# A change to a kernel

A Trainium2 kernel in raw Bass. Each change is traced through the code before it is run; then its result is given, and at the end why.

## The inputs

The reference program's inputs, by name, type and shape:

~~~text
x: float32 [3125, 256]
src: int32 [50000]
dst: int32 [50000]
L0_gnn_W1_l: float32 [256, 256]
L0_gnn_W1_r: float32 [256, 256]
L0_gnn_b1: float32 [256]
L0_gnn_W2_l: float32 [256, 256]
L0_gnn_W2_r: float32 [256, 256]
L0_gnn_b2: float32 [256]
L0_ffn_router_w: float32 [8, 256]
L0_ffn_w1: float32 [8, 256, 256]
L0_ffn_b1: float32 [8, 256]
L0_ffn_w2: float32 [8, 256, 256]
L0_ffn_b2: float32 [8, 256]
~~~

## The kernel

This version passes the check below. Parts that the changes do not touch are left out, as marked.

~~~python
from contextlib import ExitStack
import concourse.bass as bass
from concourse import mybir
F32 = mybir.dt.float32
F16 = mybir.dt.float16
I32 = mybir.dt.int32
U32 = mybir.dt.uint32
ALU = mybir.AluOpType
ACT = mybir.ActivationFunctionType
AX = mybir.AxisListType
RMAX = bass.bass_isa.ReduceOp.max
P = 128
EPS = 1e-5
EXPONENT_AT = 23
def build(nc, x, src, dst, w1l, w1r, b1, w2l, w2r, b2, router_w, ew1, eb1, ew2, eb2, out):
    N, D = x.shape
    E = src.shape[0]
    KD = D // P
    NT = -(-N // P)
    LAST = N - (NT - 1) * P
    WD = 4
    KEYS = NT * WD
    GW = 8
    HALF = 4
    TILE_GROUPS = P // (GW * WD)
    NW = -(-N // (GW * WD)) * GW
    NGROUP = NW // GW
    WPP = 112
    NG = NW // WPP
    PARTS = ((0, 4), (4, NG))
    RUN = 125
    FIRSTS = 4
    CHUNK = FIRSTS * RUN
    NCH = E // CHUNK
    ALL_COLS = 400
    ALL_ROWS = E // ALL_COLS
    AC = NT * P
    NE = router_w.shape[0]
    TOPK = 2
    BATCH = 4
    FIRST_OF = (0, 4, 8, 12, 16, 20, 23)
    NB = len(FIRST_OF)
    IN_BATCH = [b - a for a, b in zip(FIRST_OF, FIRST_OF[1:] + (NT,))]
    KEPT = 2 * BATCH
    LAST_AT = (NB - 1) * BATCH + IN_BATCH[-1] - 1
    SUMS = 4
    REGION = N + P + (-(N + P)) % 16
    MAX_TILES = (TOPK * N) // P + NE
    MIN_TILES = (TOPK * N) // P
    XW = D + 8
    COEF, CHOSEN, NODE_ID = D, D + TOPK, D + 2 * TOPK
    ACC_ROWS = (NT + 1) * P
    ACC_PARTS = 5
    assert N % ACC_PARTS == 0
    MIN_PAIRS = (TOPK * N) // P // 2
    NTAB = MAX_TILES + 6
    assert NCH <= P and NCH * CHUNK == E and ALL_ROWS <= P and ALL_ROWS * ALL_COLS == E
    assert max(IN_BATCH) <= BATCH and FIRST_OF[-1] + BATCH <= NB * BATCH
    assert NW == NG * WPP and N <= NW * WD <= AC and KEYS <= P and GW == 2 * HALF and HALF * P == 512
    with ExitStack() as ctx:
        def sb(name, shape, dt):
            return ctx.enter_context(nc.sbuf_tensor(name, shape, dt))
        def sem(name):
            return ctx.enter_context(nc.semaphore(name))
        bank = [ctx.enter_context(nc.psum_tensor(f"bank{i}", [P, 512], F32)) for i in range(4, 8)]
        counts_ps = ctx.enter_context(nc.psum_tensor("counts_ps", [P, 4, 512], F32))
        z1_dram = nc.dram_tensor("z1_dram", (NT * P, D), F32, kind="Internal").ap()
        z2_dram = nc.dram_tensor("z2_dram", (NT * P, D), F32, kind="Internal").ap()
        y2_dram = nc.dram_tensor("y2_dram", (NT * P, 2 * D), F16, kind="Internal").ap()
        acc_dram = nc.dram_tensor("acc_dram", (ACC_ROWS, D), F32, kind="Internal").ap()
        xs_dram = nc.dram_tensor("xs_dram", (NE * REGION + P, XW), F32, kind="Internal").ap()
# ... lines 72 to 106 left out
        STEP = 4
        STEPS = ALL_COLS // STEP
# ... lines 109 to 113 left out
        def early(shape, dt, parts=P):
            n = 1 if dt is F16 else 2
            for d in shape:
                n *= d
            a = adj_flat[0:parts, used[0]:used[0] + n].bitcast(dt)
            used[0] += n + n % 2
            assert used[0] <= NT * AC - AC
            return a.rearrange("p (a b) -> p a b", b=shape[1]) if len(shape) == 2 else a
# ... lines 122 to 153 left out
        def later(shape, dt, flat=onehots, used=oh_used):
            n = 1
            for d in shape:
                n *= d
            a = flat[:, used[0]:used[0] + 2 * n].bitcast(dt)
            used[0] += 2 * n
            if len(shape) == 2:
                a = a.rearrange("p (a b) -> p a b", b=shape[1])
            if len(shape) == 3:
                a = a.rearrange("p (a b c) -> p a b c", b=shape[1], c=shape[2])
            return a
        def later_h(shape):
            n = shape[0] if len(shape) == 1 else shape[0] * shape[1]
            a = onehots[:, oh_used[0]:oh_used[0] + n]
            oh_used[0] += n + n % 2
            return a if len(shape) == 1 else a.rearrange("p (a b) -> p a b", b=shape[1])
        tok = ([w_flat[:, k * XW:(k + 1) * XW] for k in range(2 * KD - 1)] + [lo_t[:, 0:2 * XW].bitcast(F32)]
               + [later([XW], F32) for _ in range(KEPT - 2 * KD)])
        pad_t = biases[:, 0:XW]
# ... lines 173 to 188 left out
        before = later_h([BATCH + 1, NE])
# ... lines 190 to 199 left out
        FREE_TILES = 2 * KD * D // P
        ew1_sb, ew2_sb, eb_sb = (adj[:, n * NE:(n + 1) * NE, 0:2 * KD * D].bitcast(F32) for n in range(3))
        assert 3 * NE <= NT and KD == 2
        def ew(of, e, k):
            return of[:, bass.ds(e, 1), k * D:(k + 1) * D].rearrange("p a n -> p (a n)")
        moe_used = [2 * KD * D]
        def expert(shape, dt):
            n = 2
            for d in shape:
                n *= d
            if moe_used[0] % AC == 0:
                moe_used[0] += 2 * KD * D
            if moe_used[0] // AC != (moe_used[0] + n - 1) // AC:
                moe_used[0] = (moe_used[0] // AC + 1) * AC + 2 * KD * D
            assert moe_used[0] % AC + n <= AC
            return later(shape, dt, adj_flat, moe_used)
        xe = [expert([XW], F32) for _ in range(2)]
        xe_t = [expert([D], F32) for _ in range(2)]
        hb = [expert([D], F32) for _ in range(2)]
        ge = [expert([D], F32) for _ in range(2)]
        ge_t = [expert([D], F32) for _ in range(2)]
        ye = [expert([D], F32) for _ in range(2)]
        ysum = [expert([D], F32) for _ in range(2)]
        ids = [expert([1], U32) for _ in range(2)]
        cof = [expert([1], F32) for _ in range(2)]
        match = [expert([TOPK], F32) for _ in range(2)]
        row_meta = expert([NTAB, XW - D], F32)
        cnt = expert([NE], F32)
        end_i = expert([NE], I32)
        nt_i = expert([NE], I32)
# ... lines 230 to 237 left out
        tab_ef = expert([NTAB], F32)
        tab_ei = expert([NTAB // 2], I32)
        tab_fi = expert([NTAB], I32)
        tab_ri = expert([NTAB], I32)
        npair_i = expert([2], I32)
        names = ["edges_in", "x_in", "w_in", "consts", "iota", "first_ge", "firsts", "chunk_ix", "start_ix",
# ... lines 244 to 247 left out
                 "masks", "prefix", "slots", "flag_out", "all_in", "all_free", "all_keys", "all_onehot",
                 "all_counted", "all_window", "all_kept", "all_done", "deg_eq", "deg_counted", "all_degrees",
                 "held", "pool_held", "pool_step", "z1_in", "table", "ends", "padded", "zeros", "meta_in",
                 "ew_in", "xe_tr", "xe_t_in", "hid", "hb_in", "ge_in", "ge_tr", "ge_t_in", "ye_ps", "ye_in", "ye_taken",
                 "added", "out_done"]
        S = {n: sem(n) for n in names}
        NQ = 5
        y2_in = [sem(f"y2_in{c}") for c in range(NQ)]
        chain = sem("dve_chain")
        chunk_in = [sem(f"chunk_in{q}") for q in range(2)]
        run_in = [sem(f"run_in{q}") for q in range(2)]
        scattered = [sem(f"scattered{q}") for q in range(2)]
        xe_in = [sem(f"xe_in{h}") for h in range(2)]
        ye_out = [sem(f"ye_out{h}") for h in range(2)]
        block = ctx.enter_context(nc.Block())
        runs_src = src[0:E].rearrange("(p c) -> p c", c=RUN)
        runs_dst = dst[0:E].rearrange("(p c) -> p c", c=RUN)
        chunks = dst.rearrange("(p c) -> p c", c=CHUNK)
        runs_of_dst = dst.rearrange("(p c) -> p c", c=RUN)
        def tile_rows(ap, t):
            return ap[bass.ds(t * P, P), :]
        def pad_experts(engine, of):
            engine.wait_ge(S["ends"], 1)
            engine.wait_ge(S["zeros"], 1)
            for e in of:
                end = engine.value_load(end_i[0:1, e:e + 1], min_val=e * REGION, max_val=e * REGION + N)
                engine.dma_start(xs_dram[bass.ds(end, P), :], pad_t).then_inc(S["padded"], 16)
        def copy_out(engine, parts):
            engine.wait_ge(S["added"], 1)
            for c in parts:
                at = slice(c * (N // ACC_PARTS), (c + 1) * (N // ACC_PARTS))
                engine.dma_start(out[at, :], acc_dram[at, :]).then_inc(S["out_done"], 16)
        @block.sync
        def _(sp):
# ... lines 282 to 334 left out
            def node_tile(t):
                sp.wait_ge(S["zx_taken"], t + 1)
                sp.dma_start(zi[:, :], tile_rows(z2_dram, t + 1)).then_inc(S["z_in"], 16)
                sp.dma_start(xt[:, :], tile_rows(x, t + 1)).then_inc(S["x_in"], 16)
                sp.wait_ge(S["u_ready"], t + 1)
                sp.dma_start(tile_rows(acc_dram, t), uo).then_inc(S["u_out"], 16)
            with sp.Fori(0, FREE_TILES) as t:
                node_tile(t)
            with sp.Fori(0, NE) as e:
                node_tile(e + FREE_TILES)
                sp.wait_ge(S["agg"], NT + FREE_TILES)
                for to, w_e in ((ew1_sb, ew1), (ew2_sb, ew2)):
                    sp.dma_start(to[:, bass.ds(e, 1), :].rearrange("p a (k n) -> p (a k) n", n=D),
                                 w_e[bass.ds(e, 1), :, :].rearrange("a (k p) n -> p (a k) n", p=P)
                                 ).then_inc(S["ew_in"], 16)
                for n, b_e in enumerate((eb1, eb2)):
                    sp.dma_start(ew(eb_sb, e, n), b_e[bass.ds(e, 1), :].to_broadcast((P, D))).then_inc(S["ew_in"], 16)
            with sp.Fori(FREE_TILES + NE, NT - 2) as t:
                node_tile(t)
# ... lines 354 to 356 left out
            for t in range(NT - 2, NT):
                sp.wait_ge(S["u_ready"], t + 1)
                sp.dma_start(acc_dram[t * P:(t + 1) * P, :], uo).then_inc(S["u_out"], 16)
            pad_experts(sp, range(0, NE // 2))
            sp.wait_ge(S["table"], 1)
            pairs = sp.value_load(npair_i[0:1, 0:1], min_val=MIN_PAIRS, max_val=(MAX_TILES + 1) // 2)
            def rows_of_pair(i):
                return [sp.value_load(tab_ri[0:1, bass.ds(i * 2 + h, 1)], min_val=0, max_val=NE * REGION)
                        for h in range(2)]
            def load_pair(i, rows_at=None):
                for h, row in enumerate(rows_at or rows_of_pair(i)):
                    sp.dma_start(xe[h], xs_dram[bass.ds(row, P), :]).then_inc(xe_in[h], 16)
            first_rows = rows_of_pair(0)
            sp.wait_ge(S["padded"], 16 * NE)
            sp.wait_ge(ye_out[1], 16)
            for q in range(2):
                sp.wait_ge(scattered[q], 16 * TOPK * len(range(q, NT, 2)))
            load_pair(0, first_rows)
            sp.wait_ge(S["xe_tr"], 1)
            sp.wait_ge(S["meta_in"], 2)
            load_pair(1)
            with sp.Fori(0, pairs) as i:
                sp.wait_ge(S["xe_tr"], i + 2)
                sp.wait_ge(S["meta_in"], i * 2 + 4)
                load_pair(i + 2)
            copy_out(sp, range(0, 3))
            sp.wait_ge(S["out_done"], 16 * ACC_PARTS)
        @block.gpsimd
        def _(pool):
            g = nc.gpsimd
            g.iota(wstart, [[WD, NW]], base=0, channel_multiplier=0).then_inc(S["iota"], 1)
            g.iota(wlo_i, [[WD * WPP, NG]], base=0, channel_multiplier=WD).then_inc(S["iota"], 1)
            g.iota(iota_4[:, :, :], [[1, P], [0, HALF]], base=1, channel_multiplier=0,
                   allow_small_or_imprecise_dtypes=True).then_inc(S["iota"], 1)
            pool.wait_ge(S["consts"], 1)
            g.affine_select(out=ident[:, :], in_=ident[:, :], compare_op=ALU.not_equal, fill=1.0, base=0,
                            pattern=[[-1, P]], channel_multiplier=1).then_inc(S["iota"], 1)
            pool.wait_ge(S["chunk_ix"], 1)
            for part, (lo, hi) in enumerate(PARTS):
                for k in range(lo, hi):
# ... lines 397 to 399 left out
            for part, (lo, hi) in enumerate(PARTS):
                pool.wait_ge(S["start_ix"], part + 1)
                for k in range(lo, hi):
                    for r, v in ((run_d, runs_dst), (run_s, runs_src)):
                        g.indirect_dma_start(r[:, k, :], None, v,
                                             bass.IndirectOffsetOnAxis(ap=start_u[:, k:k + 1], axis=1)
                                             ).then_inc(run_in[part], 16)
            pool.wait_ge(S["flag_in"], len(PARTS))
            g.partition_all_reduce(flag_all[:, :], flag[:, :], P, RMAX).then_inc(S["flag_all"], 1)
            with pool.Fori(0, NT) as t:
# ... lines 410 to 412 left out
                g.tensor_tensor(stat[:, 13:14], stat[:, 8:9], stat[:, 12:13], ALU.mult).then_inc(S["rstd_in"], 1)
            pool.wait_ge(S["agg"], 1)
            g.iota(iota_ei, [[1, NE]], base=0, channel_multiplier=0).then_inc(S["iota"], 1)
            g.iota(iota_j, [[1, NTAB]], base=0, channel_multiplier=0).then_inc(S["iota"], 1)
            pool.wait_ge(S["tri_in"], 1)
            g.affine_select(out=node[:, LAST_AT:LAST_AT + 1], in_=node[:, LAST_AT:LAST_AT + 1], compare_op=ALU.is_ge, fill=0.0,
                            base=LAST - 1, pattern=[[0, 1]], channel_multiplier=-1).then_inc(S["iota"], 1)
            g.iota(meta[:, :, NODE_ID - D:NODE_ID - D + 1], [[P, NB * BATCH], [0, 1]], base=0, channel_multiplier=1,
                   allow_small_or_imprecise_dtypes=True).then_inc(S["iota"], 1)
            g.affine_select(out=tri, in_=tri, compare_op=ALU.is_gt, fill=0.0, base=0,
                            pattern=[[1, P]], channel_multiplier=-1).then_inc(S["iota"], 1)
            def root(t):
                pool.wait_ge(S["var_in"], t + NT + 1)
                g.tensor_tensor(stat[:, 8:9], stat[:, 9:10], stat[:, 10:11], ALU.pow).then_inc(S["rstd_in"], 1)
            def scatter(t, j, rows=P):
                pool.wait_ge(S["slots"], j + 1)
                pool.sem_inc(S["pool_held"], 1)
                for k in range(TOPK):
                    g.indirect_dma_start(xs_dram, bass.IndirectOffsetOnAxis(
                        ap=slots[0:rows, t * TOPK + k:t * TOPK + k + 1], axis=0),
                        tok[t % KEPT][0:rows, :], None).then_inc(scattered[t % 2], 16)
                if t > 0:
                    pool.wait_ge(scattered[(t - 1) % 2], ((t - 1) // 2 + 1) * (16 * TOPK))
                    pool.sem_inc(S["tok_free"], 1)
            pool.wait_ge(S["zeros"], 1)
            pool.dma_start(acc_dram[NT * P:, :], pad_t[:, 0:D]).then_inc(ye_out[0], 16)
            pool.dma_start(xs_dram[NE * REGION:, :], pad_t).then_inc(ye_out[1], 16)
            pool.sem_inc(S["tok_free"], KEPT)
            to_scatter = [(t0 + q, j) for j, t0 in enumerate(FIRST_OF) for q in range(IN_BATCH[j])]
            for t in range(NT):
# ... lines 443 to 445 left out
            for t, j in to_scatter[NT - BATCH - 1:]:
                scatter(t, j, LAST if t == NT - 1 else P)
            pool.wait_ge(S["table"], 1)
            pool.wait_ge(S["u_out"], 16 * NT)
            pairs = pool.value_load(npair_i[0:1, 0:1], min_val=MIN_PAIRS, max_val=(MAX_TILES + 1) // 2)
            with pool.Fori(0, pairs) as i:
                for h in range(2):
                    first = pool.value_load(tab_fi[0:1, bass.ds(i * 2 + h, 1)], min_val=0, max_val=MAX_TILES)
                    pool.wait_ge(ye_out[0], (first + 1) // 2 * 16 + 16)
                    pool.wait_ge(ye_out[1], first // 2 * 16 + 16)
                    pool.wait_ge(S["ye_in"], i * 2 + h + 3)
                    pool.sem_inc(S["pool_held"], 1)
                    g.indirect_dma_start(acc_dram, bass.IndirectOffsetOnAxis(ap=ids[h], axis=0), ye[h], None,
                                         compute_op=ALU.add).then_inc(ye_out[h], 16)
            for h in range(2):
                pool.wait_ge(ye_out[h], pairs * 16 + 16)
            pool.sem_inc(S["added"], 1)
        def group_onehots(dve, group, slot):
            dve.wait_ge(S["counted"], group - 1)
            group_onehots_now(group, slot)
        def group_onehots_now(group, slot):
            for oh, n, of in ((oh_src, P, lo_t), (oh_key, KEYS, key_t)):
                last = nc.vector.tensor_tensor(
                    oh[0:RUN, slot, :].rearrange("p (g k w) -> p g k w", g=2, w=HALF),
                    iota_4[0:RUN, 0:n, :].rearrange("p (g k) w -> p g k w", g=1).to_broadcast((RUN, 2, n, HALF)),
                    of[0:RUN, bass.ds(group * GW, GW)].rearrange("p (g a w) -> p g a w", g=2, a=1
                                                                 ).to_broadcast((RUN, 2, n, HALF)), ALU.is_equal)
            last.then_inc(S["onehot"], 1)
        def group_counts(pe, group, slot):
            pe.wait_ge(S["onehot"], group + 1)
            for g in range(2):
                stat_g = oh_src[0:RUN, slot, g * HALF * P:(g + 1) * HALF * P].rearrange("p (k w) -> p k w", w=HALF)
                mov_g = oh_key[0:RUN, slot, g * HALF * KEYS:(g + 1) * HALF * KEYS].rearrange("p (k w) -> p k w", w=HALF)
                for h in range(HALF):
                    last = nc.tensor.matmul(counts_ps[:, 2 * slot + g, h * P:h * P + KEYS],
                                            stat_g[:, :, h:h + 1].rearrange("p k a -> p (k a)"),
                                            mov_g[:, :, h:h + 1].rearrange("p k a -> p (k a)"), start=True, stop=True)
            last.then_inc(S["counted"], 1)
        def group_keep(act, group, slot):
            act.wait_ge(S["counted"], group + 1)
            nc.scalar.activation(
                adj[:, :, bass.ds(group * GW * WD, GW * WD)].rearrange("p b (h d) -> p b h d", d=WD),
                counts_ps[:, 2 * slot:2 * slot + 2, :].rearrange("p g (w c) -> p (g w) c", w=HALF)[:, :, 0:KEYS]
                .rearrange("p h (b d) -> p b h d", d=WD),
                ACT.Copy).then_inc(S["adj_in"], 1)
        @block.vector
        def _(dve):
# ... lines 493 to 495 left out
            def link(ins):
                count[0] += 1
                ins.then_inc(chain, 1)
                dve.wait_ge(chain, base[0] + count[0])
# ... lines 500 to 577 left out
            def stats(t):
                dve.wait_ge(S["x_in"], 16 * (t + 1))
                link(v.bn_stats(stat[:, 0:6], xt[:, :]))
                dve.sem_inc(S["held"], 1)
                link(v.bn_aggr(stat[:, 6:8], stat[:, 0:6]))
                v.tensor_scalar(stat[:, 12:13], stat[:, 6:7], -1.0, None, ALU.mult)
                v.tensor_scalar(stat[:, 9:10], stat[:, 7:8], EPS, None, ALU.add).then_inc(S["var_in"], 1)
            def split_y(t, out_, scale, bias=None):
                dve.wait_ge(S["hi_in"], t + 1)
                last = v.scalar_tensor_tensor(out_[0], bank[1][:, 0:D], scale, out_[1], ALU.mult, ALU.subtract)
                if bias is not None:
                    last = v.tensor_tensor(zt[:, :], bank[1][:, D:2 * D], bias, ALU.add)
                last.then_inc(S["yz_in"], 1)
            def yrow(t):
                return (y[:, bass.ds(t, 1), 0:D].rearrange("p a n -> p (a n)"),
                        y[:, bass.ds(t, 1), D:2 * D].rearrange("p a n -> p (a n)"))
# ... lines 594 to 597 left out
            def phase1(t, first=False, groups=TILE_GROUPS):
                stats(t)
                for q in range(groups):
                    group = t * TILE_GROUPS + q
                    if first and q < 2:
                        group_onehots_now(group, q % 2)
                    else:
                        group_onehots(dve, group, q % 2)
                    if q == min(2, groups - 1) and not first:
                        split_y(t - 1, yrow(t - 1), s1)
# ... lines 608 to 630 left out
                def then(ins, at=0):
                    n[0] += 1
                    ins.then_inc(S["all_keys"], 1)
                    dve.wait_ge(S["all_keys"], at + n[0])
# ... lines 635 to 656 left out
                    dve.sem_inc(S["held"], 1)
# ... lines 658 to 672 left out
            def phase2(t, s):
                dve.wait_ge(S["z_in"], 16 * (t + 1))
                link(v.tensor_tensor(zi[:, :], zi[:, :], b1b[:, :], ALU.add))
                dve.wait_ge(S["agg"], t + 1)
                d = rdeg1[:, bass.ds(t, 1)]
                link(v.scalar_tensor_tensor(zi[:, :], counts_ps[:, s, 0:D], d, zi[:, :], ALU.mult, ALU.add))
                dve.wait_ge(S["nrm_tr"], t + NT)
                v.scalar_tensor_tensor(nrm[:, :], counts_ps[:, s, D:2 * D], d, zi[:, :], ALU.mult, ALU.add
                                       ).then_inc(S["h_in"], 1)
            def phase2_split(t, first=False):
                if first:
                    dve.wait_ge(S["z_out"], 16 * NT)
                else:
                    dve.wait_ge(S["y2_out"], 32 * t)
                split_y(t + NT, (yo[:, 0:D], yo[:, D:2 * D]), s2, b2b[:, :])
# ... lines 688 to 737 left out
                dve.sem_inc(S["held"], 1)
# ... lines 739 to 748 left out
            def each(a, n):
                return a.rearrange("p (t a) -> p t a", a=1).to_broadcast((P, a.shape[1], n))
# ... lines 751 to 755 left out
                dve.sem_inc(S["held"], 1)
# ... lines 757 to 833 left out
            of_pair = tab_ef.rearrange("p (i h) -> p i h", h=2)
            v.scalar_tensor_tensor(tab_ei, of_pair[:, :, 1:2].rearrange("p i h -> p (i h)"), float(NE),
                                   of_pair[:, :, 0:1].rearrange("p i h -> p (i h)"), ALU.mult, ALU.add)
            link(v.tensor_scalar(npair_i[:, 1:2], total, 1.0, None, ALU.add))
            v.tensor_scalar(npair_i[:, 0:1], npair_i[:, 1:2], 1, None, ALU.logical_shift_right).then_inc(S["table"], 1)
            dve.wait_ge(S["ew_in"], 16 * 4 * NE)
            dve.wait_ge(S["table"], 1)
            pairs = dve.value_load(npair_i[0:1, 0:1], min_val=MIN_PAIRS, max_val=(MAX_TILES + 1) // 2)
            def experts_of(i):
                both_of = dve.value_load(tab_ei[0:1, bass.ds(i, 1)], min_val=0, max_val=NE * NE - 1)
                return both_of % NE, both_of // NE
            def hidden(i, es):
                for h in range(2):
                    dve.wait_ge(S["hid"], i * 2 + h + 1)
                    v.tensor_tensor(hb[h], counts_ps[:, 2 + h, 0:D], ew(eb_sb, es[h], 0), ALU.add
                                    ).then_inc(S["hb_in"], 1)
            def keep_meta(i):
                for h in range(2):
                    dve.wait_ge(xe_in[h], i * 16 + 16)
                    v.tensor_copy(row_meta[:, bass.ds(i * 2 + h, 1), :].rearrange("p t c -> p (t c)"), xe[h][:, D:XW]
                                  ).then_inc(S["meta_in"], 1)
            def meta_of(i, h, lo, hi):
                return row_meta[:, bass.ds(i * 2 + h, 1), lo - D:hi - D].rearrange("p t c -> p (t c)")
            def result(i, es, first=False):
                dve.wait_ge(S["meta_in"], i * 2 + 2)
                for h in range(2):
                    link(v.scalar_tensor_tensor(match[h], meta_of(i, h, CHOSEN, NODE_ID), tab_ef[:, bass.ds(i * 2 + h, 1)],
                                                meta_of(i, h, COEF, CHOSEN), ALU.is_equal, ALU.mult))
                    link(v.tensor_reduce(cof[h], match[h], AX.X, ALU.add))
                for h in range(2):
                    dve.wait_ge(S["ye_ps"], i * 2 + h + 1)
                    link(v.tensor_tensor(ysum[h], bank[2 + h][:, 0:D], ew(eb_sb, es[h], 1), ALU.add))
                    dve.sem_inc(S["ye_taken"], 1)
                    if not first:
                        dve.wait_ge(ye_out[h], i * 16 + 16)
                    v.tensor_copy(ids[h], meta_of(i, h, NODE_ID, NODE_ID + 1))
                    v.tensor_scalar(ye[h], ysum[h], cof[h], None, ALU.mult).then_inc(S["ye_in"], 1)
            dve.sem_inc(S["ye_in"], 2)
            dve.sem_inc(S["ye_taken"], 2)
            keep_meta(0)
            hidden(0, experts_of(0))
            keep_meta(1)
            hidden(1, experts_of(1))
            result(0, experts_of(0), True)
            per = 6
            with dve.Fori(1, pairs) as i:
                start = count[0]
                base[0] = (i - 1) * per
                keep_meta(i + 1)
                hidden(i + 1, experts_of(i + 1))
                result(i, experts_of(i))
                assert count[0] - start == per
        @block.tensor
        def _(pe):
            te = nc.tensor
# ... lines 889 to 915 left out
            def transposes(t):
                for k in range(KD):
                    last = te.transpose(bank[0][:, k * P:(k + 1) * P], nrm[:, k * P:(k + 1) * P], ident[:, :])
                last.then_inc(S["nrm_tr"], 1)
            def project_half(t, k, first=False, layer1=False):
                if k == 0:
                    pe.wait_ge(S["nrm_t_in"], t + 1)
                    if not first:
                        pe.wait_ge(S["yz_in"], t)
                        if layer1:
                            pe.wait_ge(S["z1_in"], t)
                last = te.matmul(bank[1][:, :], nrm_t[:, k * P:(k + 1) * P], w[:, k, :],
                                 start=(k == 0), stop=(k == KD - 1))
                if k == KD - 1:
                    last.then_inc(S["projected"], 1)
            def project(t, layer1=False):
                for k in range(KD):
                    project_half(t, k, False, layer1)
            def counts(group, slot, fresh):
                if fresh:
                    pe.wait_ge(S["scaled"], 1)
                else:
                    pe.wait_ge(S["adj_in"], group - 1)
                group_counts(pe, group, slot)
            def phase1(t, first=False, groups=TILE_GROUPS):
                for q in range(groups):
                    counts(t * TILE_GROUPS + q, q % 2, first and q < 2)
                    if q == 1:
                        pe.wait_ge(S["normed"], t + 1)
                        if not first:
                            pe.wait_ge(S["nrm_t_in"], t)
                        transposes(t)
                    if q >= 2:
                        project_half(t, q - 2, first, True)
                if groups == 2:
                    project(t, True)
# ... lines 952 to 955 left out
            def aggregate(t, s, mid=None, ready=None, between={}, sums=counts_ps):
                for b in range(NT):
                    if ready is not None:
                        ready(b)
                    if mid is not None and b == NT // 3:
                        mid()
                    if b in between:
                        between[b]()
                    last = te.matmul(sums[:, s, :], adj[:, b, bass.ds(t * P, P)], y[:, b, :],
                                     start=(b == 0), stop=(b == NT - 1))
                last.then_inc(S["agg"], 1)
            def last_tile_in(b):
                if b == NT - 1:
                    pe.wait_ge(S["yz_in"], NT)
                    pe.wait_ge(S["z1_in"], NT)
            def phase2(t, s, fresh=False, first=False):
                if not fresh:
                    pe.wait_ge(S["h_in"], t - 1)
                def mid():
                    pe.wait_ge(S["h_in"], t)
                    pe.wait_ge(S["nrm_t_in"], t + NT - 1)
                    transposes(t + NT - 1)
                aggregate(t, s, None if first else mid, ready=last_tile_in if fresh and first else None)
                if not first:
                    project(t + NT - 1)
# ... lines 981 to 1015 left out
            def turn_token(t):
                pe.wait_ge(S["normed"], t + 1 + NT)
                pe.wait_ge(S["nrm_t_in"], t + 2 * NT)
                for c in range(KD):
                    last = te.transpose(bank[0][:, c * P:(c + 1) * P], tok[t % KEPT][:, c * P:(c + 1) * P], ident[:, :])
                last.then_inc(S["nrm_tr"], 1)
            def score(t):
                j = max(n for n in range(NB) if FIRST_OF[n] <= t)
                q = t - FIRST_OF[j]
                pe.wait_ge(S["nrm_t_in"], t + 1 + 2 * NT)
                if q == 0 and j > 0:
                    pe.wait_ge(S["logits_in"], j)
                for c in range(KD):
                    last = te.matmul(bank[1][:, q * NE:(q + 1) * NE], nrm_t[:, c * P:(c + 1) * P], rw_t[:, c, :],
                                     start=(c == 0), stop=(c == KD - 1))
                last.then_inc(S["logits"], 1)
            def prefix(j):
                pe.wait_ge(S["masks"], j + 1)
                te.matmul(bank[3][:, 0:BATCH * NE], tri, both.rearrange("p t e -> p (t e)"), start=True, stop=False)
                te.matmul(bank[3][:, 0:BATCH * NE], ones_h, before[:, 0:BATCH, :].rearrange("p t e -> p (t e)"),
                          start=False, stop=True)
                te.matmul(bank[3][:, BATCH * NE:(BATCH + 1) * NE], ones_h,
                          before[:, BATCH:, :].rearrange("p t e -> p (t e)"), start=True, stop=True
                          ).then_inc(S["prefix"], 1)
            def first_reads(b):
                if b % (NT // NQ) == 0:
                    pe.wait_ge(y2_in[b // (NT // NQ)], 16)
# ... lines 1043 to 1060 left out
            prefix(NB - 1)
            def turn_rows(i):
                for h in range(2):
                    pe.wait_ge(xe_in[h], i * 16 + 16)
                    for k in range(KD):
                        last = te.transpose(counts_ps[:, h, k * P:(k + 1) * P], xe[h][:, k * P:(k + 1) * P], ident[:, :])
                last.then_inc(S["xe_tr"], 1)
            pe.wait_ge(S["table"], 1)
            pairs = pe.value_load(npair_i[0:1, 0:1], min_val=MIN_PAIRS, max_val=(MAX_TILES + 1) // 2)
            turn_rows(0)
            pe.wait_ge(S["ew_in"], 16 * 4 * NE)
            def experts_of(i):
                both_of = pe.value_load(tab_ei[0:1, bass.ds(i, 1)], min_val=0, max_val=NE * NE - 1)
                return both_of % NE, both_of // NE
            def hidden(i, es):
                for h in range(2):
                    pe.wait_ge(S["xe_t_in"], i * 2 + h + 1)
                    for k in range(KD):
                        last = te.matmul(counts_ps[:, 2 + h, 0:D], xe_t[h][:, k * P:(k + 1) * P], ew(ew1_sb, es[h], k),
                                         start=(k == 0), stop=(k == KD - 1))
                    last.then_inc(S["hid"], 1)
            def turn_hidden(i):
                for h in range(2):
                    pe.wait_ge(S["ge_in"], i * 2 + h + 1)
                    for k in range(KD):
                        last = te.transpose(bank[h][:, k * P:(k + 1) * P], ge[h][:, k * P:(k + 1) * P], ident[:, :])
                    last.then_inc(S["ge_tr"], 1)
            def result(i, es):
                for h in range(2):
                    pe.wait_ge(S["ge_t_in"], i * 2 + h + 1)
                    pe.wait_ge(S["ye_taken"], i * 2 + h + 1)
                    for k in range(KD):
                        last = te.matmul(bank[2 + h][:, 0:D], ge_t[h][:, k * P:(k + 1) * P], ew(ew2_sb, es[h], k),
                                         start=(k == 0), stop=(k == KD - 1))
                    last.then_inc(S["ye_ps"], 1)
            hidden(0, experts_of(0))
            turn_rows(1)
            turn_hidden(0)
            hidden(1, experts_of(1))
            with pe.Fori(0, pairs) as i:
                result(i, experts_of(i))
                turn_rows(i + 2)
                es = experts_of(i + 2)
                turn_hidden(i + 1)
                hidden(i + 2, es)
        @block.scalar
        def _(act):
            a = nc.scalar
# ... lines 1109 to 1112 left out
            def turn(t, func):
                act.wait_ge(S["nrm_tr"], t + 1)
                act.wait_ge(S["projected"], t)
                a.activation(nrm_t[:, :], bank[0][:, 0:D], func).then_inc(S["nrm_t_in"], 1)
            def high(t, to, scale):
                act.wait_ge(S["projected"], t + 1)
                a.activation(to, bank[1][:, 0:D], ACT.Copy, scale=scale).then_inc(S["hi_in"], 1)
            def phase1(t, first=False, groups=TILE_GROUPS):
                for q in range(groups):
                    if q == 0:
# ... lines 1123 to 1146 left out
            with act.If(act.value_load(flag_i[0:1, 0:1], min_val=0, max_val=1) == 1):
# ... lines 1148 to 1154 left out
                act.sem_inc(S["all_done"], 1)
            def phase2(t, first=False):
                turn(t + NT, ACT.Relu)
                if not first:
                    act.wait_ge(S["y2_out"], 32 * t)
                high(t + NT, yo[:, D:2 * D], scl_i[:, 9:10].bitcast(F32))
# ... lines 1161 to 1163 left out
            def phase3(t):
                act.wait_ge(S["nrm_tr"], t + 1 + 2 * NT)
                a.activation(nrm_t[:, :], bank[0][:, 0:D], ACT.Copy).then_inc(S["nrm_t_in"], 1)
            def powers(j):
                act.wait_ge(S["top"], j + 1)
                a.activation(ex, less, ACT.Exp).then_inc(S["expd"], 1)
# ... lines 1170 to 1173 left out
                    powers(max(n for n in range(NB) if FIRST_OF[n] <= t))
            pad_experts(act, range(NE // 2, NE))
            act.wait_ge(S["table"], 1)
            pairs = act.value_load(npair_i[0:1, 0:1], min_val=MIN_PAIRS, max_val=(MAX_TILES + 1) // 2)
            def turn_rows():
                for h in range(2):
                    a.activation(xe_t[h], counts_ps[:, h, 0:D], ACT.Copy).then_inc(S["xe_t_in"], 1)
            a.activation(scl[:, 14:15], scl[:, 8:9], ACT.Gelu)
            def gelu(i):
                for h in range(2):
                    act.wait_ge(S["hb_in"], i * 2 + h + 1)
                    a.activation(ge[h], hb[h], ACT.Gelu).then_inc(S["ge_in"], 1)
            act.wait_ge(S["xe_tr"], 1)
            turn_rows()
            gelu(0)
            act.wait_ge(S["xe_tr"], 2)
            turn_rows()
            with act.Fori(0, pairs) as i:
                for h in range(2):
                    act.wait_ge(S["ge_tr"], i * 2 + h + 1)
                    a.activation(ge_t[h], bank[h][:, 0:D], ACT.Copy).then_inc(S["ge_t_in"], 1)
                gelu(i + 1)
                act.wait_ge(S["xe_tr"], i + 3)
                turn_rows()
            copy_out(act, range(3, ACC_PARTS))
_INS = ["x", "src", "dst", "L0_gnn_W1_l", "L0_gnn_W1_r", "L0_gnn_b1", "L0_gnn_W2_l", "L0_gnn_W2_r", "L0_gnn_b2",
        "L0_ffn_router_w", "L0_ffn_w1", "L0_ffn_b1", "L0_ffn_w2", "L0_ffn_b2"]
def kernel(**inputs):
# ... lines 1202 to 1207 left out
    for name in _INS:
        a = _np.ascontiguousarray(inputs[name])
        arrays[f"in_{name}"] = a
        args.append(nc.dram_tensor(f"in_{name}", a.shape, _mybir.dt.from_np(a.dtype), kind="ExternalInput").ap())
    out = nc.dram_tensor("out_0", arrays["in_x"].shape, F32, kind="ExternalOutput").ap()
# ... lines 1213 to 1217 left out
~~~

## The check

Each version is built for the chip and then run in the instruction-level simulator with its race detector on. The run must end, and the outputs must be finite and agree with the reference within bounds. A version can fail by a data race, a semaphore race, a deadlock, NaN or inf, wrong values, a read of memory that it has not written, or a refusal by the build. The simulator fills memory that was never written with NaN and refuses most reads of bytes that still belong to an earlier tile. The race detector takes semaphore waits and drains, with what follows from them, as order. Queue order serves between TensorE's matmuls and transposes, except in the row-tile case below; on another engine it does not order a compute instruction's write after an earlier compute instruction's read, whatever the distance. It also counts as data races, when nothing orders them, two engines on one PSUM bank and 32-partition quadrant, reads included; two matmuls from different row tiles of one tiling mode into one bank and quadrant; and two Pool instructions in which different Q7 cores both read or both write the same 16 partitions, the cores being counted from each operand's start partition. A wait on an engine's compute instruction covers its earlier compute instructions. Most reads of SBUF or PSUM bytes last written under another tensor's name are refused, padding included.

## Change 1, to the kernel above

~~~diff
--- before.py
+++ after.py
@@ -52,7 +52,9 @@
     ACC_ROWS = (NT + 1) * P
     ACC_PARTS = 5
     assert N % ACC_PARTS == 0
-    MIN_PAIRS = (TOPK * N) // P // 2
+    MIN_QUADS = (TOPK * N) // P // 4
+    MAX_QUADS = (MAX_TILES + 3) // 4
+    assert 4 * MAX_QUADS + 4 <= MAX_TILES + 6
     NTAB = MAX_TILES + 6
     assert NCH <= P and NCH * CHUNK == E and ALL_ROWS <= P and ALL_ROWS * ALL_COLS == E
     assert max(IN_BATCH) <= BATCH and FIRST_OF[-1] + BATCH <= NB * BATCH
@@ -218,12 +220,12 @@
         hb = [expert([D], F32) for _ in range(2)]
         ge = [expert([D], F32) for _ in range(2)]
         ge_t = [expert([D], F32) for _ in range(2)]
-        ye = [expert([D], F32) for _ in range(2)]
+        ye = [[expert([D], F32) for _ in range(2)] for _ in range(2)]
         ysum = [expert([D], F32) for _ in range(2)]
-        ids = [expert([1], U32) for _ in range(2)]
-        cof = [expert([1], F32) for _ in range(2)]
+        ids = [[expert([1], U32) for _ in range(2)] for _ in range(2)]
         match = [expert([TOPK], F32) for _ in range(2)]
-        row_meta = expert([NTAB, XW - D], F32)
+        tab_c = expert([NTAB], F32)
+        tab_id = expert([NTAB], F32)
         cnt = expert([NE], F32)
         end_i = expert([NE], I32)
         nt_i = expert([NE], I32)
@@ -248,8 +250,8 @@
                  "masks", "prefix", "slots", "flag_out", "all_in", "all_free", "all_keys", "all_onehot",
                  "all_counted", "all_window", "all_kept", "all_done", "deg_eq", "deg_counted", "all_degrees",
                  "held", "pool_held", "pool_step", "z1_in", "table", "ends", "padded", "zeros", "meta_in",
-                 "ew_in", "xe_tr", "xe_t_in", "hid", "hb_in", "ge_in", "ge_tr", "ge_t_in", "ye_ps", "ye_in", "ye_taken",
-                 "added", "out_done"]
+                 "ew_in", "xe_tr", "xe_t_in", "hid", "hb_in", "ge_in", "ge_tr", "ge_t_in", "ye_ps", "ye_in",
+                 "added", "out_done", "ysum_in"]
         S = {n: sem(n) for n in names}
         NQ = 5
         y2_in = [sem(f"y2_in{c}") for c in range(NQ)]
@@ -258,7 +260,7 @@
         run_in = [sem(f"run_in{q}") for q in range(2)]
         scattered = [sem(f"scattered{q}") for q in range(2)]
         xe_in = [sem(f"xe_in{h}") for h in range(2)]
-        ye_out = [sem(f"ye_out{h}") for h in range(2)]
+        ye_out = [[sem(f"ye_out{s}{h}") for h in range(2)] for s in range(2)]
         block = ctx.enter_context(nc.Block())
         runs_src = src[0:E].rearrange("(p c) -> p c", c=RUN)
         runs_dst = dst[0:E].rearrange("(p c) -> p c", c=RUN)
@@ -359,7 +361,7 @@
                 sp.dma_start(acc_dram[t * P:(t + 1) * P, :], uo).then_inc(S["u_out"], 16)
             pad_experts(sp, range(0, NE // 2))
             sp.wait_ge(S["table"], 1)
-            pairs = sp.value_load(npair_i[0:1, 0:1], min_val=MIN_PAIRS, max_val=(MAX_TILES + 1) // 2)
+            quads = sp.value_load(npair_i[0:1, 0:1], min_val=MIN_QUADS, max_val=MAX_QUADS)
             def rows_of_pair(i):
                 return [sp.value_load(tab_ri[0:1, bass.ds(i * 2 + h, 1)], min_val=0, max_val=NE * REGION)
                         for h in range(2)]
@@ -368,17 +370,21 @@
                     sp.dma_start(xe[h], xs_dram[bass.ds(row, P), :]).then_inc(xe_in[h], 16)
             first_rows = rows_of_pair(0)
             sp.wait_ge(S["padded"], 16 * NE)
-            sp.wait_ge(ye_out[1], 16)
+            for h in range(2):
+                sp.wait_ge(ye_out[1][h], 16)
             for q in range(2):
                 sp.wait_ge(scattered[q], 16 * TOPK * len(range(q, NT, 2)))
             load_pair(0, first_rows)
             sp.wait_ge(S["xe_tr"], 1)
             sp.wait_ge(S["meta_in"], 2)
             load_pair(1)
-            with sp.Fori(0, pairs) as i:
-                sp.wait_ge(S["xe_tr"], i + 2)
-                sp.wait_ge(S["meta_in"], i * 2 + 4)
-                load_pair(i + 2)
+            with sp.Fori(0, quads) as n:
+                for s in range(2):
+                    sp.wait_ge(S["xe_tr"], n * 2 + (s + 2))
+                    sp.sem_inc(S["held"], 1)
+                    sp.wait_ge(S["meta_in"], n * 4 + (2 * s + 4))
+                    sp.sem_inc(S["held"], 1)
+                    load_pair(n * 2 + (s + 2))
             copy_out(sp, range(0, 3))
             sp.wait_ge(S["out_done"], 16 * ACC_PARTS)
         @block.gpsimd
@@ -435,8 +441,10 @@
                     pool.wait_ge(scattered[(t - 1) % 2], ((t - 1) // 2 + 1) * (16 * TOPK))
                     pool.sem_inc(S["tok_free"], 1)
             pool.wait_ge(S["zeros"], 1)
-            pool.dma_start(acc_dram[NT * P:, :], pad_t[:, 0:D]).then_inc(ye_out[0], 16)
-            pool.dma_start(xs_dram[NE * REGION:, :], pad_t).then_inc(ye_out[1], 16)
+            for h in range(2):
+                half = slice(h * (P // 2), (h + 1) * (P // 2))
+                pool.dma_start(acc_dram[NT * P:, :][half, :], pad_t[half, 0:D]).then_inc(ye_out[0][h], 16)
+                pool.dma_start(xs_dram[NE * REGION:, :][half, :], pad_t[half, :]).then_inc(ye_out[1][h], 16)
             pool.sem_inc(S["tok_free"], KEPT)
             to_scatter = [(t0 + q, j) for j, t0 in enumerate(FIRST_OF) for q in range(IN_BATCH[j])]
             for t in range(NT):
@@ -447,18 +455,20 @@
                 scatter(t, j, LAST if t == NT - 1 else P)
             pool.wait_ge(S["table"], 1)
             pool.wait_ge(S["u_out"], 16 * NT)
-            pairs = pool.value_load(npair_i[0:1, 0:1], min_val=MIN_PAIRS, max_val=(MAX_TILES + 1) // 2)
-            with pool.Fori(0, pairs) as i:
-                for h in range(2):
-                    first = pool.value_load(tab_fi[0:1, bass.ds(i * 2 + h, 1)], min_val=0, max_val=MAX_TILES)
-                    pool.wait_ge(ye_out[0], (first + 1) // 2 * 16 + 16)
-                    pool.wait_ge(ye_out[1], first // 2 * 16 + 16)
-                    pool.wait_ge(S["ye_in"], i * 2 + h + 3)
-                    pool.sem_inc(S["pool_held"], 1)
-                    g.indirect_dma_start(acc_dram, bass.IndirectOffsetOnAxis(ap=ids[h], axis=0), ye[h], None,
-                                         compute_op=ALU.add).then_inc(ye_out[h], 16)
-            for h in range(2):
-                pool.wait_ge(ye_out[h], pairs * 16 + 16)
+            quads = pool.value_load(npair_i[0:1, 0:1], min_val=MIN_QUADS, max_val=MAX_QUADS)
+            with pool.Fori(0, quads) as n:
+                for s in range(2):
+                    for h in range(2):
+                        j = n * 4 + (2 * s + h)
+                        first = pool.value_load(tab_fi[0:1, bass.ds(j, 1)], min_val=0, max_val=MAX_TILES)
+                        for q in range(4):
+                            pool.wait_ge(ye_out[q // 2][q % 2], (first + (3 - q)) // 4 * 16 + 16)
+                        pool.wait_ge(S["ye_in"], n * 4 + (2 * s + h + 3))
+                        pool.sem_inc(S["pool_held"], 1)
+                        g.indirect_dma_start(acc_dram, bass.IndirectOffsetOnAxis(ap=ids[s][h], axis=0), ye[s][h], None,
+                                             compute_op=ALU.add).then_inc(ye_out[s][h], 16)
+            for q in range(4):
+                pool.wait_ge(ye_out[q // 2][q % 2], quads * 16 + 16)
             pool.sem_inc(S["added"], 1)
         def group_onehots(dve, group, slot):
             dve.wait_ge(S["counted"], group - 1)
@@ -834,11 +844,11 @@
             of_pair = tab_ef.rearrange("p (i h) -> p i h", h=2)
             v.scalar_tensor_tensor(tab_ei, of_pair[:, :, 1:2].rearrange("p i h -> p (i h)"), float(NE),
                                    of_pair[:, :, 0:1].rearrange("p i h -> p (i h)"), ALU.mult, ALU.add)
-            link(v.tensor_scalar(npair_i[:, 1:2], total, 1.0, None, ALU.add))
-            v.tensor_scalar(npair_i[:, 0:1], npair_i[:, 1:2], 1, None, ALU.logical_shift_right).then_inc(S["table"], 1)
+            link(v.tensor_scalar(npair_i[:, 1:2], total, 3.0, None, ALU.add))
+            v.tensor_scalar(npair_i[:, 0:1], npair_i[:, 1:2], 2, None, ALU.logical_shift_right).then_inc(S["table"], 1)
             dve.wait_ge(S["ew_in"], 16 * 4 * NE)
             dve.wait_ge(S["table"], 1)
-            pairs = dve.value_load(npair_i[0:1, 0:1], min_val=MIN_PAIRS, max_val=(MAX_TILES + 1) // 2)
+            quads = dve.value_load(npair_i[0:1, 0:1], min_val=MIN_QUADS, max_val=MAX_QUADS)
             def experts_of(i):
                 both_of = dve.value_load(tab_ei[0:1, bass.ds(i, 1)], min_val=0, max_val=NE * NE - 1)
                 return both_of % NE, both_of // NE
@@ -850,39 +860,30 @@
             def keep_meta(i):
                 for h in range(2):
                     dve.wait_ge(xe_in[h], i * 16 + 16)
-                    v.tensor_copy(row_meta[:, bass.ds(i * 2 + h, 1), :].rearrange("p t c -> p (t c)"), xe[h][:, D:XW]
-                                  ).then_inc(S["meta_in"], 1)
-            def meta_of(i, h, lo, hi):
-                return row_meta[:, bass.ds(i * 2 + h, 1), lo - D:hi - D].rearrange("p t c -> p (t c)")
-            def result(i, es, first=False):
+                    j = i * 2 + h
+                    v.tensor_copy(tab_id[:, bass.ds(j, 1)], xe[h][:, NODE_ID:NODE_ID + 1])
+                    v.scalar_tensor_tensor(match[h], xe[h][:, CHOSEN:NODE_ID], tab_ef[:, bass.ds(j, 1)],
+                                           xe[h][:, COEF:CHOSEN], ALU.is_equal, ALU.mult,
+                                           accum_out=tab_c[:, bass.ds(j, 1)]).then_inc(S["meta_in"], 1)
+            def result(i, n, s, es):
                 dve.wait_ge(S["meta_in"], i * 2 + 2)
                 for h in range(2):
-                    link(v.scalar_tensor_tensor(match[h], meta_of(i, h, CHOSEN, NODE_ID), tab_ef[:, bass.ds(i * 2 + h, 1)],
-                                                meta_of(i, h, COEF, CHOSEN), ALU.is_equal, ALU.mult))
-                    link(v.tensor_reduce(cof[h], match[h], AX.X, ALU.add))
-                for h in range(2):
                     dve.wait_ge(S["ye_ps"], i * 2 + h + 1)
-                    link(v.tensor_tensor(ysum[h], bank[2 + h][:, 0:D], ew(eb_sb, es[h], 1), ALU.add))
-                    dve.sem_inc(S["ye_taken"], 1)
-                    if not first:
-                        dve.wait_ge(ye_out[h], i * 16 + 16)
-                    v.tensor_copy(ids[h], meta_of(i, h, NODE_ID, NODE_ID + 1))
-                    v.tensor_scalar(ye[h], ysum[h], cof[h], None, ALU.mult).then_inc(S["ye_in"], 1)
-            dve.sem_inc(S["ye_in"], 2)
-            dve.sem_inc(S["ye_taken"], 2)
+                    dve.wait_ge(S["ye_in"], i * 2 + h + 1)
+                    dve.wait_ge(ye_out[s][h], n * 16 + 16)
+                    v.tensor_copy(ids[s][h], tab_id[:, bass.ds(i * 2 + h, 1)])
+                    v.tensor_tensor(ysum[h], bank[2 + h][:, 0:D], ew(eb_sb, es[h], 1), ALU.add
+                                    ).then_inc(S["ysum_in"], 1)
             keep_meta(0)
             hidden(0, experts_of(0))
             keep_meta(1)
             hidden(1, experts_of(1))
-            result(0, experts_of(0), True)
-            per = 6
-            with dve.Fori(1, pairs) as i:
-                start = count[0]
-                base[0] = (i - 1) * per
-                keep_meta(i + 1)
-                hidden(i + 1, experts_of(i + 1))
-                result(i, experts_of(i))
-                assert count[0] - start == per
+            with dve.Fori(0, quads) as n:
+                for s in range(2):
+                    i = n * 2 + s
+                    keep_meta(i + 2)
+                    result(i, n, s, experts_of(i))
+                    hidden(i + 2, experts_of(i + 2))
         @block.tensor
         def _(pe):
             te = nc.tensor
@@ -1066,7 +1067,7 @@
                         last = te.transpose(counts_ps[:, h, k * P:(k + 1) * P], xe[h][:, k * P:(k + 1) * P], ident[:, :])
                 last.then_inc(S["xe_tr"], 1)
             pe.wait_ge(S["table"], 1)
-            pairs = pe.value_load(npair_i[0:1, 0:1], min_val=MIN_PAIRS, max_val=(MAX_TILES + 1) // 2)
+            quads = pe.value_load(npair_i[0:1, 0:1], min_val=MIN_QUADS, max_val=MAX_QUADS)
             turn_rows(0)
             pe.wait_ge(S["ew_in"], 16 * 4 * NE)
             def experts_of(i):
@@ -1088,21 +1089,24 @@
             def result(i, es):
                 for h in range(2):
                     pe.wait_ge(S["ge_t_in"], i * 2 + h + 1)
-                    pe.wait_ge(S["ye_taken"], i * 2 + h + 1)
+                    pe.wait_ge(S["ysum_in"], i * 2 + h + 1)
                     for k in range(KD):
                         last = te.matmul(bank[2 + h][:, 0:D], ge_t[h][:, k * P:(k + 1) * P], ew(ew2_sb, es[h], k),
                                          start=(k == 0), stop=(k == KD - 1))
                     last.then_inc(S["ye_ps"], 1)
+            pe.sem_inc(S["ysum_in"], 2)
             hidden(0, experts_of(0))
             turn_rows(1)
             turn_hidden(0)
             hidden(1, experts_of(1))
-            with pe.Fori(0, pairs) as i:
-                result(i, experts_of(i))
-                turn_rows(i + 2)
-                es = experts_of(i + 2)
-                turn_hidden(i + 1)
-                hidden(i + 2, es)
+            with pe.Fori(0, quads) as n:
+                for s in range(2):
+                    i = n * 2 + s
+                    result(i, experts_of(i))
+                    turn_rows(i + 2)
+                    es = experts_of(i + 2)
+                    turn_hidden(i + 1)
+                    hidden(i + 2, es)
         @block.scalar
         def _(act):
             a = nc.scalar
@@ -1174,7 +1178,7 @@
                     powers(max(n for n in range(NB) if FIRST_OF[n] <= t))
             pad_experts(act, range(NE // 2, NE))
             act.wait_ge(S["table"], 1)
-            pairs = act.value_load(npair_i[0:1, 0:1], min_val=MIN_PAIRS, max_val=(MAX_TILES + 1) // 2)
+            quads = act.value_load(npair_i[0:1, 0:1], min_val=MIN_QUADS, max_val=MAX_QUADS)
             def turn_rows():
                 for h in range(2):
                     a.activation(xe_t[h], counts_ps[:, h, 0:D], ACT.Copy).then_inc(S["xe_t_in"], 1)
@@ -1188,13 +1192,27 @@
             gelu(0)
             act.wait_ge(S["xe_tr"], 2)
             turn_rows()
-            with act.Fori(0, pairs) as i:
+            def turn_hidden(i):
                 for h in range(2):
                     act.wait_ge(S["ge_tr"], i * 2 + h + 1)
                     a.activation(ge_t[h], bank[h][:, 0:D], ACT.Copy).then_inc(S["ge_t_in"], 1)
-                gelu(i + 1)
-                act.wait_ge(S["xe_tr"], i + 3)
-                turn_rows()
+            def weigh(i, n, s):
+                for h in range(2):
+                    act.wait_ge(S["ysum_in"], i * 2 + h + 3)
+                    act.wait_ge(ye_out[s][h], n * 16 + 16)
+                    a.activation(ye[s][h], ysum[h], ACT.Copy, scale=tab_c[:, bass.ds(i * 2 + h, 1)]
+                                 ).then_inc(S["ye_in"], 1)
+            act.sem_inc(S["ye_in"], 2)
+            turn_hidden(0)
+            gelu(1)
+            with act.Fori(0, quads) as n:
+                for s in range(2):
+                    i = n * 2 + s
+                    act.wait_ge(S["xe_tr"], i + 3)
+                    turn_rows()
+                    turn_hidden(i + 1)
+                    weigh(i, n, s)
+                    gelu(i + 2)
             copy_out(act, range(3, ACC_PARTS))
 _INS = ["x", "src", "dst", "L0_gnn_W1_l", "L0_gnn_W1_r", "L0_gnn_b1", "L0_gnn_W2_l", "L0_gnn_W2_r", "L0_gnn_b2",
         "L0_ffn_router_w", "L0_ffn_w1", "L0_ffn_b1", "L0_ffn_w2", "L0_ffn_b2"]
~~~

### Trace

1. The diff, in order.
- Constants: `MIN_QUADS`, `MAX_QUADS` and an assert over `NTAB`.
- Buffers: `ye` and `ids` become two sets of two. `cof` and `row_meta` go; `tab_c` and `tab_id` come.
- Semaphores: `ye_taken` goes, `ysum_in` comes, and `ye_out` becomes 2x2.
- SP: the trip covers two pairs.
- Pool: the pad fills are split into halves, and the scatter loop covers four tiles with four `ye_out` waits.
- Vector: the count is `(total + 3) >> 2`, `keep_meta` computes the coefficient, and `result` writes `ids` and `ysum`.
- TensorE: `ysum_in` guards banks 2 and 3.
- ScalarE: `weigh` writes `ye`.

2. Do the table indices stay inside? `NW == NG * WPP` with FIRST_OF ending at 23 gives NW = 784, so N is 3105 to 3136 and NT = 25. Then 2N // 128 is 48 (49 only at 3136, which 5 does not divide). Taking NE = 8 as an example (`3 * NE <= NT` allows it), MAX_TILES = 56, MAX_QUADS = 14, and 60 <= 62. The last trip has n = 13, s = 1, i = 27. It loads pair 29, entries 58 and 59, below NTAB = 62. `tab_ei` has 31 entries and is read at 29. The new assert closes this.

3. Who writes `tab_c` and `tab_id`? `keep_meta` writes both after `xe_in[h]`, and its second instruction increments `meta_in`. `result` waits `meta_in >= i*2+2` and then reads `tab_id`. ScalarE reads `tab_c` after `ysum_in >= i*2+h+3`, which Vector raises after that wait. For i = 0, h = 0 the value 3 is the seed 2 plus the first Vector increment. The write precedes the read. The fp32 [P,1] scale operand and the fp32 ids copy to U32 are legal forms. The Trainium skill does not say how `accum_out` folds here beyond naming an accumulator output; a sum is the evident intent.

4. Is `match[h]` overwritten unsafely? Nothing reads it now. The next `keep_meta` waits `xe_in`, whose load SP issued after `meta_in`. The same chain protects `xe[h]` against Vector, and `xe_tr` protects it against TensorE. Closed.

5. Is `ysum[h]` reused too early? Vector waits `ye_in >= i*2+h+1`. i = 0 takes ScalarE's seed of 2; i = 1, h = 0 needs 3, the first `weigh`. Banks 2 and 3: TensorE waits `ysum_in >= i*2+h+1`, and at i = 1 the value 3 is Vector's first read. Its own seed precedes its first wait. No wait can be met by a different set of increments.

6. Are `ye[s][h]` and `ids[s][h]` safe under their DMA? Both writers wait `ye_out[s][h] >= n*16+16`. At n = 0 that is the seed; at n = 1 it is 32, the first scatter of that slot. Pool waits `ye_in >= n*4+2s+h+3`, and through `ysum_in` this also covers `ids`. Each half fill has its own semaphore, and SP waits both `ye_out[1][h]`. Closed.

7. Can the loops lock? TensorE does result(0), turn_rows(2), turn_hidden(1), hidden(2). ScalarE waits `xe_tr >= 3`, turns rows, copies hidden 1, weighs 0, then does gelu(2). Vector does keep_meta(2), result(0), hidden(2). gelu(1) came before the loop, so `turn_hidden(1)` has its `ge_in`. result(1) needs `ysum_in` 3 and 4, which Vector raises once result(0)'s `ye_ps` comes. The next trip repeats this, and the last one uses prefetched dummy pairs. No cycle.

8. Are the other reused buffers ordered? `xe_t` is rewritten after `xe_tr >= i+3`, behind hidden(i+1) on TensorE. `ge_t` is rewritten after `ge_tr` of i+1, behind result(i). `ge` is rewritten after `hb_in` of i+2, hence after `hid`, behind turn_hidden(i+1). `counts_ps` 2 and 3 are rewritten after `ge_in`, which follows Vector's read. Closed.

9. Are the four Pool counts right? Tiles below `first` with index % 4 == q number `(first + (3 - q)) // 4`. For first = 5 this gives 2, 1, 1, 1, which is correct. Real tiles of one expert hold distinct nodes, so they may run unordered after the tiles below `first`.

10. What do extra tiles do? Formerly `(total + 1) >> 1` pairs ran, so at most one tile lay past `total`. Now `(total + 3) >> 2` quads run, so up to three do. `tab_ri` has maximum NE * REGION, the block Pool fills from `pad_t`; a tile past the end appears to read it. Every such tile then carries the same 128 ids, pointing at the spare rows `acc_dram[NT * P:]`.

11. Does anything order two of these scatters? Take total = 53, quads = 14, tiles 53, 54 and 55. The lines that fill `tab_fi` are left out. Its maximum of MAX_TILES, one more than any real first tile can be, suggests first = total = 53 for all three. The waits then cover 14, 13, 13 and 13 tiles, that is 0 to 52. Tile 54 never waits for tile 53. Its slot wait is `ye_out[1][0] >= n*16+16`, an earlier quad, and `ye_in` speaks of ScalarE's write only.

12. Would slot reuse order them? No. The slots are [0][1], [1][0] and [1][1], all different. The Trainium skill's DMA page says that two DMAs are not ordered by a queue, and that an accumulating DMA beside another access of the same bytes must wait for its semaphore. The values added may all be zero, which hides the loss in the result but not the race.

13. When does this occur? With total % 4 equal to 1 or 2 there are three or two extra tiles, and they clash. With 3 or 0 there is one or none. With eight experts and about 48.8 full tiles of pairs, about four part-filled tiles' worth is added, so 53 is the likeliest total, with 52 and 54 next. This depends on data and on the left-out table lines.

14. Weighing: the pipeline of `ysum`, `ye` and `ids` closes everywhere. The open place is several padding tiles accumulating into the same spare rows of `acc_dram` with only `first` between them. The forecast is a DRAM data race between padding scatters in the last quad. A pass remains quite possible if the total leaves at most one extra tile or the table orders them; the riskiest access would then be that same scatter, closed by the `ye_out` waits on `first`.

Verdict before the run: it fails with a data race (chance of passing: 45 in 100).

### Result

The version passed the check. It also gave the right result on a Trainium2 chip.

## Why change 1 passed

A near version failed with a semaphore race:

~~~text
SemaphoreRace: DVE (I-5964) waits for semaphore $197 ye_out0 >= 48, which can be met by Pool (I-995) (incremented it to 48) and also by Pool (I-1071) (incremented it to 64): on hardware the wait may pass after either.
~~~

From that version to this one (the hunks that bear on the fault; 2 others are left out):

~~~diff
--- before.py
+++ after.py
@@ -261,5 +261,5 @@
         scattered = [sem(f"scattered{q}") for q in range(2)]
         xe_in = [sem(f"xe_in{h}") for h in range(2)]
-        ye_out = [sem(f"ye_out{h}") for h in range(2)]
+        ye_out = [[sem(f"ye_out{s}{h}") for h in range(2)] for s in range(2)]
         block = ctx.enter_context(nc.Block())
         runs_src = src[0:E].rearrange("(p c) -> p c", c=RUN)
@@ -372,5 +372,5 @@
             sp.wait_ge(S["padded"], 16 * NE)
             for h in range(2):
-                sp.wait_ge(ye_out[h], 32)
+                sp.wait_ge(ye_out[1][h], 16)
             for q in range(2):
                 sp.wait_ge(scattered[q], 16 * TOPK * len(range(q, NT, 2)))
@@ -444,6 +444,6 @@
             for h in range(2):
                 half = slice(h * (P // 2), (h + 1) * (P // 2))
-                pool.dma_start(acc_dram[NT * P:, :][half, :], pad_t[half, 0:D]).then_inc(ye_out[h], 16)
-                pool.dma_start(xs_dram[NE * REGION:, :][half, :], pad_t[half, :]).then_inc(ye_out[h], 16)
+                pool.dma_start(acc_dram[NT * P:, :][half, :], pad_t[half, 0:D]).then_inc(ye_out[0][h], 16)
+                pool.dma_start(xs_dram[NE * REGION:, :][half, :], pad_t[half, :]).then_inc(ye_out[1][h], 16)
             pool.sem_inc(S["tok_free"], KEPT)
             to_scatter = [(t0 + q, j) for j, t0 in enumerate(FIRST_OF) for q in range(IN_BATCH[j])]
@@ -462,12 +462,12 @@
                         j = n * 4 + (2 * s + h)
                         first = pool.value_load(tab_fi[0:1, bass.ds(j, 1)], min_val=0, max_val=MAX_TILES)
-                        pool.wait_ge(ye_out[0], (first + 1) // 2 * 16 + 32)
-                        pool.wait_ge(ye_out[1], first // 2 * 16 + 32)
+                        for q in range(4):
+                            pool.wait_ge(ye_out[q // 2][q % 2], (first + (3 - q)) // 4 * 16 + 16)
                         pool.wait_ge(S["ye_in"], n * 4 + (2 * s + h + 3))
                         pool.sem_inc(S["pool_held"], 1)
                         g.indirect_dma_start(acc_dram, bass.IndirectOffsetOnAxis(ap=ids[s][h], axis=0), ye[s][h], None,
-                                             compute_op=ALU.add).then_inc(ye_out[h], 16)
-            for h in range(2):
-                pool.wait_ge(ye_out[h], quads * 32 + 32)
+                                             compute_op=ALU.add).then_inc(ye_out[s][h], 16)
+            for q in range(4):
+                pool.wait_ge(ye_out[q // 2][q % 2], quads * 16 + 16)
             pool.sem_inc(S["added"], 1)
         def group_onehots(dve, group, slot):
@@ -866,10 +866,10 @@
                                            xe[h][:, COEF:CHOSEN], ALU.is_equal, ALU.mult,
                                            accum_out=tab_c[:, bass.ds(j, 1)]).then_inc(S["meta_in"], 1)
-            def result(i, s, es):
+            def result(i, n, s, es):
                 dve.wait_ge(S["meta_in"], i * 2 + 2)
                 for h in range(2):
                     dve.wait_ge(S["ye_ps"], i * 2 + h + 1)
                     dve.wait_ge(S["ye_in"], i * 2 + h + 1)
-                    dve.wait_ge(ye_out[h], i * 16 + 16)
+                    dve.wait_ge(ye_out[s][h], n * 16 + 16)
                     v.tensor_copy(ids[s][h], tab_id[:, bass.ds(i * 2 + h, 1)])
                     v.tensor_tensor(ysum[h], bank[2 + h][:, 0:D], ew(eb_sb, es[h], 1), ALU.add
@@ -1197,8 +1197,8 @@
                     act.wait_ge(S["ge_tr"], i * 2 + h + 1)
                     a.activation(ge_t[h], bank[h][:, 0:D], ACT.Copy).then_inc(S["ge_t_in"], 1)
-            def weigh(i, s):
+            def weigh(i, n, s):
                 for h in range(2):
                     act.wait_ge(S["ysum_in"], i * 2 + h + 3)
-                    act.wait_ge(ye_out[h], i * 16 + 16)
+                    act.wait_ge(ye_out[s][h], n * 16 + 16)
                     a.activation(ye[s][h], ysum[h], ACT.Copy, scale=tab_c[:, bass.ds(i * 2 + h, 1)]
                                  ).then_inc(S["ye_in"], 1)
~~~

The easiest place to break was the completion count of the four scatters that two buffer sets allow in flight. In the near version, `ye[0][0]` and `ye[1][0]` both incremented `ye_out[0]`. After the two fills it stood at 32, so the first scatter took it to 48 and the next to 64. Vector's `dve.wait_ge(ye_out[h], i * 16 + 16)` is 48 at i = 2. Neither `ye_in` nor ScalarE's wait (32 at i = 1, the two fills) held back the second scatter until the first had ended; Pool's waits on `first` do so only when the second tile belongs to a later expert. The message names these two increments.

The DMA skill page gives the hazard: engines finish independently, so two DMAs in flight on one semaphore can fill each other's count. It asks for one semaphore per slot in flight.

The passing version has `ye_out[s][h]`. Before its next use ScalarE waits `act.wait_ge(ye_out[s][h], n * 16 + 16)`, then writes `ye[s][h]` and raises `ye_in`. Pool waits `n * 4 + (2 * s + h + 3)` on that before it issues. Each semaphore therefore has one DMA outstanding. The fills are separated too: each has its own semaphore.

The kernel before the change shared one semaphore per `h` safely, because it had one `ye[h]` and Vector waited `ye_out[h]` before rewriting it.

The trace in hindsight. The forecast built in steps 10 to 14 went wrong. The count of up to three extra tiles, the different slots and the skill page's rule are right, but the forecast assumed that `tab_fi` holds `first` = `total` for every tile past the end, that `pad_t` gives all those tiles the same 128 ids, and that the total is 53. The bound `max_val=MAX_TILES` is only a limit on a load and settles none of these. Step 2 took NE = 8 as an example, though the printed inputs give it (`L0_ffn_router_w` is [8, 256]); in step 13 only the total of 53 was a likelihood. The arithmetic on remainders is right, but no printed line gives the total. The run reported no such race; which assumption fails is not shown by it.

Step 6 closed the real risk too quickly. It matched wait values to scatters but did not ask whether a second DMA could be raising the same semaphore. The chain `ye_out[s][h]`, `ye_in`, Pool issue, printed in full, answers that. Its remark that each half fill has its own semaphore is correct. The counts in steps 2, 5 and 9 hold.

To carry over. When a change adds a buffer set for DMAs, check for each wait on a completion semaphore that every increment it does not count is ordered after the wait or after the increments it counts, by following the slot's wait to the next issue. A `value_load` bound is no evidence of the value loaded.
